# Full decoder layer plus attention layer as one hand-synchronised five-engine pipeline with bf16-split score stacks

A Trainium2 kernel in raw Bass, reviewed for correctness before it was run.

## The reference

~~~python
import numpy as np
import jax
import jax.numpy as jnp
def _softmax(x, axis=-1):
    return jax.nn.softmax(x, axis=axis)
def _gelu(x):
    return jax.nn.gelu(x, approximate=True)
def _silu(x):
    return jax.nn.silu(x)
def _sigmoid(x):
    return jax.nn.sigmoid(x)
def _layernorm(x, axis=-1, eps=1e-05):
    m = jnp.mean(x, axis=axis, keepdims=True)
    v = jnp.var(x, axis=axis, keepdims=True)
    return (x - m) / jnp.sqrt(v + eps)
def _scatter_add(tgt, idx, src, axis=0):
    return tgt.at[idx].add(src)
def _segment_sum(src, seg, n):
    return jax.ops.segment_sum(src, seg, n)
kernel_name = 'mk_xattn_seq_d2_seqx_r8_ad8e8a'
def setup_inputs(seed: int=0):
    np.random.seed(seed)
    _w = jnp.asarray
    def _rec_inputs():
        import jax
        import jax.numpy as jnp
        _rk = jax.random.key(seed)
        x = 7.22e-05 + 1 * jax.random.normal(jax.random.fold_in(_rk, 1), (16, 128, 128), jnp.float32)
        _lenS = 128 - jax.random.randint(jax.random.fold_in(_rk, 7), (16,), 0, max(1, 128 // 4) + 1, jnp.int32)
        _lenS2 = 128 - jax.random.randint(jax.random.fold_in(_rk, 8), (16,), 0, max(1, 128 // 4) + 1, jnp.int32)
        _ctx_1024P = jax.random.normal(jax.random.fold_in(_rk, 11), (16, 16, 128), jnp.float32)
        _ctx_1024c = jax.random.dirichlet(jax.random.fold_in(_rk, 511), 0.3 * jnp.ones((16,), jnp.float32), (16, 128))
        _ctx_1024t = jnp.einsum('bsk,bkd->bsd', _ctx_1024c, _ctx_1024P)
        _ctx_1024t = _ctx_1024t * jax.lax.rsqrt(jnp.mean(jnp.square(_ctx_1024t)) + 1e-12) * 0.953939
        ctx_1024 = 4.13588e-05 + 0.999923 * (_ctx_1024t + 0.3 * jax.random.normal(jax.random.fold_in(_rk, 611), (16, 128, 128), jnp.float32))
        _validS = jnp.arange(128)[None, :] < _lenS[:, None]
        _validS2 = jnp.arange(128)[None, :] < _lenS2[:, None]
        _causal = jnp.tril(jnp.ones((128, 128), dtype=bool))
        mask_Bx1x1xS2_if1 = jnp.where(jnp.ones((16, 1, 1, 128), dtype=bool), 1, 0).astype(jnp.int32)
        mask_Bx1xSxS2_if1 = jnp.where(jnp.ones((16, 1, 128, 128), dtype=bool), 1, 0).astype(jnp.int32)
        return (x, ctx_1024, mask_Bx1x1xS2_if1, mask_Bx1xSxS2_if1)
    x, ctx_1024, mask_Bx1x1xS2_if1, mask_Bx1xSxS2_if1 = _rec_inputs()
    def _L0_xattn_setup():
        import jax, jax.numpy as jnp
        import numpy as np
        D_MODEL = 128
        NUM_HEADS = 16
        D_FF = 512
        D_K = D_MODEL // NUM_HEADS
        LN_EPS = 1e-05
        def _linear(x, w, b):
            return jnp.einsum('bsd,od->bso', x, w) + b
        def _layernorm(x, g, b):
            mu = jnp.mean(x, axis=-1, keepdims=True)
            var = jnp.mean(jnp.square(x - mu), axis=-1, keepdims=True)
            return (x - mu) * jax.lax.rsqrt(var + LN_EPS) * g + b
        def _mha(q_in, kv_in, mask, wq, bq, wk, bk, wv, bv, wo, bo):
            B, Sq, _ = q_in.shape
            Sk = kv_in.shape[1]
            q = _linear(q_in, wq, bq).reshape(B, Sq, NUM_HEADS, D_K).transpose(0, 2, 1, 3)
            k = _linear(kv_in, wk, bk).reshape(B, Sk, NUM_HEADS, D_K).transpose(0, 2, 1, 3)
            v = _linear(kv_in, wv, bv).reshape(B, Sk, NUM_HEADS, D_K).transpose(0, 2, 1, 3)
            scores = jnp.einsum('bhqd,bhkd->bhqk', q, k) / jnp.sqrt(jnp.asarray(D_K, q.dtype))
            scores = jnp.where(mask == 0, jnp.asarray(-1000000000.0, scores.dtype), scores)
            attn = jax.nn.softmax(scores, axis=-1)
            out = jnp.einsum('bhqk,bhkd->bhqd', attn, v)
            out = out.transpose(0, 2, 1, 3).reshape(B, Sq, D_MODEL)
            return _linear(out, wo, bo)
        key = jax.random.key(seed)
        ks = jax.random.split(key, 24)
        B, S = (4, 256)
        s = 0.02
        d = {'tgt': jax.random.normal(ks[0], (B, S, D_MODEL), jnp.float32), 'enc_output': jax.random.normal(ks[1], (B, S, D_MODEL), jnp.float32), 'src_mask': jnp.ones((B, 1, 1, S), jnp.int32), 'tgt_mask': jnp.ones((B, 1, S, S), jnp.int32)}
        names = ['sa_wq', 'sa_wk', 'sa_wv', 'sa_wo', 'ca_wq', 'ca_wk', 'ca_wv', 'ca_wo']
        for i, n in enumerate(names):
            d[n] = jax.random.normal(ks[2 + i], (D_MODEL, D_MODEL), jnp.float32) * s
            d[n.replace('w', 'b')] = jnp.zeros((D_MODEL,), jnp.float32)
        d['ffn_w1'] = jax.random.normal(ks[10], (D_FF, D_MODEL), jnp.float32) * s
        d['ffn_b1'] = jnp.zeros((D_FF,), jnp.float32)
        d['ffn_w2'] = jax.random.normal(ks[11], (D_MODEL, D_FF), jnp.float32) * s
        d['ffn_b2'] = jnp.zeros((D_MODEL,), jnp.float32)
        for i in (1, 2, 3):
            d[f'ln{i}_g'] = jnp.ones((D_MODEL,), jnp.float32)
            d[f'ln{i}_b'] = jnp.zeros((D_MODEL,), jnp.float32)
        return d
    _L0_xattn_all = _L0_xattn_setup()
    _L0_xattn_in = {k: v for k, v in _L0_xattn_all.items() if k in ('sa_wq', 'sa_bq', 'sa_wk', 'sa_bk', 'sa_wv', 'sa_bv', 'sa_wo', 'sa_bo', 'ca_wq', 'ca_bq', 'ca_wk', 'ca_bk', 'ca_wv', 'ca_bv', 'ca_wo', 'ca_bo', 'ffn_w1', 'ffn_b1', 'ffn_w2', 'ffn_b2', 'ln1_g', 'ln1_b', 'ln2_g', 'ln2_b', 'ln3_g', 'ln3_b')}
    del _L0_xattn_all
    def _L1_xattn_setup():
        import jax, jax.numpy as jnp
        import numpy as np
        EMBED = 128
        HEADS = 16
        HEAD_DIM = EMBED // HEADS
        LN_EPS = 1e-05
        def _split_heads(x):
            B, L, _ = x.shape
            return x.reshape(B, L, HEADS, HEAD_DIM).transpose(0, 2, 1, 3)
        key = jax.random.key(seed)
        ks = jax.random.split(key, 12)
        B, LQ, LK = (2, 256, 256)
        s = 1.0 / np.sqrt(EMBED)
        inp = {'query_seq': jax.random.normal(ks[0], (B, LQ, EMBED), jnp.float32), 'key_value_seq': jax.random.normal(ks[1], (B, LK, EMBED), jnp.float32), 'prompt_size': 0, 'Wq': jax.random.normal(ks[2], (EMBED, EMBED), jnp.float32) * s, 'bq': jnp.zeros((EMBED,), jnp.float32), 'Wk': jax.random.normal(ks[3], (EMBED, EMBED), jnp.float32) * s, 'bk': jnp.zeros((EMBED,), jnp.float32), 'Wv': jax.random.normal(ks[4], (EMBED, EMBED), jnp.float32) * s, 'bv': jnp.zeros((EMBED,), jnp.float32), 'Wo': jax.random.normal(ks[5], (EMBED, EMBED), jnp.float32) * s, 'bo': jnp.zeros((EMBED,), jnp.float32), 'ln_gamma': jnp.ones((EMBED,), jnp.float32), 'ln_beta': jnp.zeros((EMBED,), jnp.float32)}
        return inp
    _L1_xattn_all = _L1_xattn_setup()
    _L1_xattn_in = {k: v for k, v in _L1_xattn_all.items() if k in ('Wq', 'bq', 'Wk', 'bk', 'Wv', 'bv', 'Wo', 'bo', 'ln_gamma', 'ln_beta')}
    del _L1_xattn_all
    return {'x': x, 'ctx_1024': ctx_1024, 'mask_Bx1x1xS2_if1': mask_Bx1x1xS2_if1, 'mask_Bx1xSxS2_if1': mask_Bx1xSxS2_if1, 'L0_xattn_sa_wq': _L0_xattn_in['sa_wq'], 'L0_xattn_sa_bq': _L0_xattn_in['sa_bq'], 'L0_xattn_sa_wk': _L0_xattn_in['sa_wk'], 'L0_xattn_sa_bk': _L0_xattn_in['sa_bk'], 'L0_xattn_sa_wv': _L0_xattn_in['sa_wv'], 'L0_xattn_sa_bv': _L0_xattn_in['sa_bv'], 'L0_xattn_sa_wo': _L0_xattn_in['sa_wo'], 'L0_xattn_sa_bo': _L0_xattn_in['sa_bo'], 'L0_xattn_ca_wq': _L0_xattn_in['ca_wq'], 'L0_xattn_ca_bq': _L0_xattn_in['ca_bq'], 'L0_xattn_ca_wk': _L0_xattn_in['ca_wk'], 'L0_xattn_ca_bk': _L0_xattn_in['ca_bk'], 'L0_xattn_ca_wv': _L0_xattn_in['ca_wv'], 'L0_xattn_ca_bv': _L0_xattn_in['ca_bv'], 'L0_xattn_ca_wo': _L0_xattn_in['ca_wo'], 'L0_xattn_ca_bo': _L0_xattn_in['ca_bo'], 'L0_xattn_ffn_w1': _L0_xattn_in['ffn_w1'], 'L0_xattn_ffn_b1': _L0_xattn_in['ffn_b1'], 'L0_xattn_ffn_w2': _L0_xattn_in['ffn_w2'], 'L0_xattn_ffn_b2': _L0_xattn_in['ffn_b2'], 'L0_xattn_ln1_g': _L0_xattn_in['ln1_g'], 'L0_xattn_ln1_b': _L0_xattn_in['ln1_b'], 'L0_xattn_ln2_g': _L0_xattn_in['ln2_g'], 'L0_xattn_ln2_b': _L0_xattn_in['ln2_b'], 'L0_xattn_ln3_g': _L0_xattn_in['ln3_g'], 'L0_xattn_ln3_b': _L0_xattn_in['ln3_b'], 'L1_xattn_Wq': _L1_xattn_in['Wq'], 'L1_xattn_bq': _L1_xattn_in['bq'], 'L1_xattn_Wk': _L1_xattn_in['Wk'], 'L1_xattn_bk': _L1_xattn_in['bk'], 'L1_xattn_Wv': _L1_xattn_in['Wv'], 'L1_xattn_bv': _L1_xattn_in['bv'], 'L1_xattn_Wo': _L1_xattn_in['Wo'], 'L1_xattn_bo': _L1_xattn_in['bo'], 'L1_xattn_ln_gamma': _L1_xattn_in['ln_gamma'], 'L1_xattn_ln_beta': _L1_xattn_in['ln_beta']}
def reference(x, ctx_1024, mask_Bx1x1xS2_if1, mask_Bx1xSxS2_if1, L0_xattn_sa_wq, L0_xattn_sa_bq, L0_xattn_sa_wk, L0_xattn_sa_bk, L0_xattn_sa_wv, L0_xattn_sa_bv, L0_xattn_sa_wo, L0_xattn_sa_bo, L0_xattn_ca_wq, L0_xattn_ca_bq, L0_xattn_ca_wk, L0_xattn_ca_bk, L0_xattn_ca_wv, L0_xattn_ca_bv, L0_xattn_ca_wo, L0_xattn_ca_bo, L0_xattn_ffn_w1, L0_xattn_ffn_b1, L0_xattn_ffn_w2, L0_xattn_ffn_b2, L0_xattn_ln1_g, L0_xattn_ln1_b, L0_xattn_ln2_g, L0_xattn_ln2_b, L0_xattn_ln3_g, L0_xattn_ln3_b, L1_xattn_Wq, L1_xattn_bq, L1_xattn_Wk, L1_xattn_bk, L1_xattn_Wv, L1_xattn_bv, L1_xattn_Wo, L1_xattn_bo, L1_xattn_ln_gamma, L1_xattn_ln_beta):
    import jax
    import jax.numpy as jnp
    def _L0_xattn_ref(tgt, enc_output, src_mask, tgt_mask, sa_wq, sa_bq, sa_wk, sa_bk, sa_wv, sa_bv, sa_wo, sa_bo, ca_wq, ca_bq, ca_wk, ca_bk, ca_wv, ca_bv, ca_wo, ca_bo, ffn_w1, ffn_b1, ffn_w2, ffn_b2, ln1_g, ln1_b, ln2_g, ln2_b, ln3_g, ln3_b):
        import jax, jax.numpy as jnp
        import numpy as np
        D_MODEL = 128
        NUM_HEADS = 16
        D_FF = 512
        D_K = D_MODEL // NUM_HEADS
        LN_EPS = 1e-05
        def _linear(x, w, b):
            return jnp.einsum('bsd,od->bso', x, w) + b
        def _layernorm(x, g, b):
            mu = jnp.mean(x, axis=-1, keepdims=True)
            var = jnp.mean(jnp.square(x - mu), axis=-1, keepdims=True)
            return (x - mu) * jax.lax.rsqrt(var + LN_EPS) * g + b
        def _mha(q_in, kv_in, mask, wq, bq, wk, bk, wv, bv, wo, bo):
            B, Sq, _ = q_in.shape
            Sk = kv_in.shape[1]
            q = _linear(q_in, wq, bq).reshape(B, Sq, NUM_HEADS, D_K).transpose(0, 2, 1, 3)
            k = _linear(kv_in, wk, bk).reshape(B, Sk, NUM_HEADS, D_K).transpose(0, 2, 1, 3)
            v = _linear(kv_in, wv, bv).reshape(B, Sk, NUM_HEADS, D_K).transpose(0, 2, 1, 3)
            scores = jnp.einsum('bhqd,bhkd->bhqk', q, k) / jnp.sqrt(jnp.asarray(D_K, q.dtype))
            scores = jnp.where(mask == 0, jnp.asarray(-1000000000.0, scores.dtype), scores)
            attn = jax.nn.softmax(scores, axis=-1)
            out = jnp.einsum('bhqk,bhkd->bhqd', attn, v)
            out = out.transpose(0, 2, 1, 3).reshape(B, Sq, D_MODEL)
            return _linear(out, wo, bo)
        t2 = _mha(tgt, tgt, tgt_mask, sa_wq, sa_bq, sa_wk, sa_bk, sa_wv, sa_bv, sa_wo, sa_bo)
        x = _layernorm(tgt + t2, ln1_g, ln1_b)
        t2 = _mha(x, enc_output, src_mask, ca_wq, ca_bq, ca_wk, ca_bk, ca_wv, ca_bv, ca_wo, ca_bo)
        x = _layernorm(x + t2, ln2_g, ln2_b)
        t2 = _linear(jax.nn.relu(_linear(x, ffn_w1, ffn_b1)), ffn_w2, ffn_b2)
        return _layernorm(x + t2, ln3_g, ln3_b)
    def _L1_xattn_ref(query_seq, key_value_seq, prompt_size, Wq, bq, Wk, bk, Wv, bv, Wo, bo, ln_gamma, ln_beta):
        import jax, jax.numpy as jnp
        import numpy as np
        EMBED = 128
        HEADS = 16
        HEAD_DIM = EMBED // HEADS
        LN_EPS = 1e-05
        def _split_heads(x):
            B, L, _ = x.shape
            return x.reshape(B, L, HEADS, HEAD_DIM).transpose(0, 2, 1, 3)
        q = _split_heads(query_seq @ Wq.T + bq)
        k = _split_heads(key_value_seq @ Wk.T + bk)
        v = _split_heads(key_value_seq @ Wv.T + bv)
        scores = jnp.einsum('bhqd,bhkd->bhqk', q, k) / np.sqrt(HEAD_DIM).astype(np.float32)
        attn = jax.nn.softmax(scores, axis=-1)
        ctx = jnp.einsum('bhqk,bhkd->bhqd', attn, v)
        B, H, LQ, Dh = ctx.shape
        ctx = ctx.transpose(0, 2, 1, 3).reshape(B, LQ, H * Dh)
        out = ctx @ Wo.T + bo
        x = out + query_seq
        mu = jnp.mean(x, axis=-1, keepdims=True)
        var = jnp.var(x, axis=-1, keepdims=True)
        return (x - mu) * jax.lax.rsqrt(var + LN_EPS) * ln_gamma + ln_beta
    x = _L0_xattn_ref(x, ctx_1024, mask_Bx1x1xS2_if1, mask_Bx1xSxS2_if1, L0_xattn_sa_wq, L0_xattn_sa_bq, L0_xattn_sa_wk, L0_xattn_sa_bk, L0_xattn_sa_wv, L0_xattn_sa_bv, L0_xattn_sa_wo, L0_xattn_sa_bo, L0_xattn_ca_wq, L0_xattn_ca_bq, L0_xattn_ca_wk, L0_xattn_ca_bk, L0_xattn_ca_wv, L0_xattn_ca_bv, L0_xattn_ca_wo, L0_xattn_ca_bo, L0_xattn_ffn_w1, L0_xattn_ffn_b1, L0_xattn_ffn_w2, L0_xattn_ffn_b2, L0_xattn_ln1_g, L0_xattn_ln1_b, L0_xattn_ln2_g, L0_xattn_ln2_b, L0_xattn_ln3_g, L0_xattn_ln3_b)
    x = _L1_xattn_ref(x, ctx_1024, 0, L1_xattn_Wq, L1_xattn_bq, L1_xattn_Wk, L1_xattn_bk, L1_xattn_Wv, L1_xattn_bv, L1_xattn_Wo, L1_xattn_bo, L1_xattn_ln_gamma, L1_xattn_ln_beta)
    return x
_drawn_inputs = setup_inputs
def setup_inputs(seed=0):
    import zlib
    import numpy as np
    out = dict(_drawn_inputs(seed))
    spreads = {'L0_xattn_sa_bq': (0.0, 0.8),
     'L0_xattn_sa_bk': (0.0, 2.0),
     'L0_xattn_sa_bv': (0.0, 0.408),
     'L0_xattn_sa_bo': (0.0, 0.1),
     'L0_xattn_ca_bq': (0.0, 2.0),
     'L0_xattn_ca_bk': (0.0, 2.0),
     'L0_xattn_ca_bv': (0.0, 0.366),
     'L0_xattn_ca_bo': (0.0, 0.1),
     'L0_xattn_ffn_b1': (0.0, 0.315),
     'L0_xattn_ffn_b2': (0.0, 0.1),
     'L0_xattn_ln1_g': (1.0, 0.2),
     'L0_xattn_ln1_b': (0.0, 0.1),
     'L0_xattn_ln2_g': (1.0, 0.2),
     'L0_xattn_ln2_b': (0.0, 0.1),
     'L0_xattn_ln3_g': (1.0, 0.2),
     'L0_xattn_ln3_b': (0.0, 0.1),
     'L1_xattn_bq': (0.0, 0.39),
     'L1_xattn_bk': (0.0, 2.0),
     'L1_xattn_bv': (0.0, 0.1),
     'L1_xattn_bo': (0.0, 0.1),
     'L1_xattn_ln_gamma': (1.0, 0.2),
     'L1_xattn_ln_beta': (0.0, 0.1)}
    factors = {'L0_xattn_sa_wq': 8.0,
     'L0_xattn_sa_wk': 8.0,
     'L0_xattn_sa_wv': 8.0,
     'L0_xattn_sa_wo': 2.789,
     'L0_xattn_ca_wq': 8.0,
     'L0_xattn_ca_wk': 8.0}
    for name, (base, spread) in spreads.items():
        noise = np.random.default_rng([zlib.crc32(name.encode()), seed]).standard_normal(out[name].shape)
        drawn = base * np.exp(spread * noise) if base else spread * noise
        out[name] = jnp.asarray(drawn.astype(out[name].dtype))
    for name, factor in factors.items():
        out[name] = (out[name] * factor).astype(out[name].dtype)
    return out
~~~

## The kernel

A first version; none has passed the check yet.

The kernel runs self-attention, cross-attention, the feed-forward block and a second attention layer for 16 batches as one software pipeline of 48 units, with explicit semaphores on all five engines. Q and K are split into three bf16 parts and stacked along the contraction axis, so one 97-row bf16 matmul yields near-fp32 scores for a pair of heads. The row maxima are transposed and loaded as extra query rows, so a second, transposed score matmul delivers already shifted logits to Exp. Group projections, feed-forward work and layer norms are slotted between the units.

~~~python
import concourse.bass as bass
from concourse import mybir
from contextlib import ExitStack
F32 = mybir.dt.float32
BF16 = mybir.dt.bfloat16
I32 = mybir.dt.int32
U32 = mybir.dt.uint32
ALU = mybir.AluOpType
ACT = mybir.ActivationFunctionType
AX = mybir.AxisListType
B, S, D, H, DK, FF = 16, 128, 128, 16, 8, 512
PAIRS = H // 2
LAYERS = 3
GB = 4
GT = GB * S
NG = B // GB
UNITS, GROUPS = LAYERS * B, LAYERS * NG
CH = H // 4
NPROD = 6
Q_PART = [0, 0, 0, 1, 1, 2]
K_PART = [0, 1, 2, 0, 1, 0]
MASK_ROW = 16 * NPROD
MAX_ROW = MASK_ROW + 1
K_SCORES = MAX_ROW
SCALE = float(1.0 / DK ** 0.5)
NEG = -float(2 ** 30)
EPS = 1e-5
STACKS = 3
PROBS = 6
WQ, WK, WV, WO, W1, W2 = 0, 3 * D, 6 * D, 9 * D, 12 * D, 12 * D + FF
WCOLS = W2 + FF
VBQ, VBK, VBV, VB1, VG, VB = 0, 3, 6, 9, 13, 16
VCOLS = 19
R_BOSA, R_G, R_B, R_BO = 0, 1, 5, 9
ROWS = 12
BK_S, BK_ST, BK_PV, BK_X, BK_G, BK_Y = 0, 2, 4, 5, 6, 7
def schedule():
    tasks = []
    for g in range(GROUPS):
        s = 4 * g
        tasks += [(s - 8, 2, "K", g), (s - 8, 3, "V", g), (s - 7, 3, "Q", g)]
        if g < NG:
            tasks += [(s - 8, 0, "A", g)]
        else:
            tasks += [(s - 7, 2, "X", g)]
        if g >= 2 * NG:
            tasks += [(s - 9, 0, "FX", g), (s - 9, 1, "H0", g), (s - 9, 2, "H1", g), (s - 9, 3, "H2", g),
                      (s - 8, 0, "H3", g), (s - 8, 1, "F2", g)]
    return sorted(tasks)
def build(nc, x_tok, x_t, ctx_t, mask_k, mask_qk, weights, vectors, rows, k_rows, q_rows, ident_in, out):
    tasks = schedule()
    index = {(kind, g): n for n, (_, _, kind, g) in enumerate(tasks)}
    at = {(slot, step): (kind, g) for slot, step, kind, g in tasks}
    first_slot, last_slot = -8, UNITS + 3
    steps = [(s, i) for s in range(first_slot, last_slot + 1) for i in range(CH)]
    ctx = ExitStack()
    with ctx:
        def sb(name, shape, dt=F32):
            return ctx.enter_context(nc.sbuf_tensor(name, shape, dt))
        def sem(name):
            return ctx.enter_context(nc.semaphore(name))
        w = sb("w", [128, WCOLS])
        vec = sb("vec", [128, VCOLS])
        row = sb("row", [128, ROWS, D])
        ident = sb("ident", [128, 128])
        identb = sb("identb", [128, 128], BF16)
        xt = sb("xt", [128, B * S])
        ct = sb("ct", [128, B * S])
        res = sb("res", [128, B, D])
        norm = sb("norm", [128, B, D])
        rsum = sb("rsum", [128, 2, GB, D])
        stat = sb("stat", [128, GB, 6])
        mv = sb("mv", [128, GB, 2])
        fstat = sb("fstat", [128, GB, 6])
        fmv = sb("fmv", [128, GB, 2])
        rstd = sb("rstd", [128, 2, GB])
        vareps = sb("vareps", [128, 2, GB])
        mhalf = sb("mhalf", [128, GB])
        xg = sb("xg", [128, GT])
        hid = sb("hid", [128, 4, GT])
        qst = [sb(f"qst{n}", [128, PAIRS, GT], BF16) for n in range(STACKS)]
        kst = [sb(f"kst{n}", [128, PAIRS, 2, GT], BF16) for n in range(STACKS)]
        vst = [sb(f"vst{n}", [128, GB, H, 32]) for n in range(STACKS)]
        full = {m: sb(f"full{m}", [128, GT]) for m in "QK"}
        rest = {m: sb(f"rest{m}", [128, GT]) for m in "QK"}
        part = {m: sb(f"part{m}", [128, 3, GT], BF16) for m in "QK"}
        probs = sb("probs", [128, PROBS, 4, S])
        qscale = sb("qscale", [128, GT])
        cscale = sb("cscale", [128, B])
        anyk = sb("anyk", [128, B], BF16)
        anyf = sb("anyf", [128, B])
        mqk = sb("mqk", [128, B, S], BF16)
        mk = sb("mk", [128, B, S], BF16)
        zrow = sb("zrow", [1, GT], BF16)
        negm = sb("negm", [128, 2, H])
        nrest = sb("nrest", [128, 2, H])
        nparts = sb("nparts", [128, 3, H], BF16)
        mt = sb("mt", [48, 2, S], BF16)
        o9 = sb("o9", [128, CH, S])
        rec = sb("rec", [128, H])
        onorm = sb("onorm", [128, D])
        onT = sb("onT", [128, S])
        fin = sb("fin", [128, 2, GB, D])
        ps = ctx.enter_context(nc.psum_tensor("ps", [128, 8, 512], F32))
        mqk_in = norm[:, :, :].bitcast(I32)
        mk_in = hid[:, :, :].bitcast(I32).rearrange("p a (b k) -> p (a b) k", k=S)
        ld_w, ld_vec, ld_row, ld_id = sem("ld_w"), sem("ld_vec"), sem("ld_row"), sem("ld_id")
        ld_x, ld_c, ld_res, ld_mqk, ld_mk = sem("ld_x"), sem("ld_c"), sem("ld_res"), sem("ld_mqk"), sem("ld_mk")
        zeroed = [sem(f"zeroed{n}") for n in range(STACKS)]
        ld_rows = [sem(f"ld_rows{n}") for n in range(STACKS)]
        stacked = [sem(f"stacked{n}") for n in range(STACKS)]
        ident_ready, const_ready, masks_ready = sem("ident_ready"), sem("const_ready"), sem("masks_ready")
        mask_step, bias_rows = sem("mask_step"), sem("bias_rows")
        g_ready, g_evac = sem("g_ready"), sem("g_evac")
        s_ready, max_done = sem("s_ready"), sem("max_done")
        nparts_step, nparts_done, mt_ready, mt_evac = sem("nparts_step"), sem("nparts_done"), sem("mt_ready"), sem("mt_evac")
        max_loaded = [sem("max_loaded0"), sem("max_loaded1")]
        st_ready, exp_done, pv_done, o9_evac = sem("st_ready"), sem("exp_done"), sem("pv_done"), sem("o9_evac")
        ox_ready, rec_done, onorm_done, ot_ready, ot_evac = (
            sem("ox_ready"), sem("rec_done"), sem("onorm_done"), sem("ot_ready"), sem("ot_evac"))
        wo_ready, resid_done, stat_done, mv_done = sem("wo_ready"), sem("resid_done"), sem("stat_done"), sem("mv_done")
        fres_done, fstat_done, fmv_done = sem("fres_done"), sem("fstat_done"), sem("fmv_done")
        vareps_done, rstd_done, norm_done, gain_done, res_done = (
            sem("vareps_done"), sem("rstd_done"), sem("norm_done"), sem("gain_done"), sem("res_done"))
        p1 = {m: sem(f"part1_{m}") for m in "QK"}
        r1 = {m: sem(f"rest_{m}") for m in "QK"}
        p2 = {m: sem(f"part2_{m}") for m in "QK"}
        p3 = {m: sem(f"part3_{m}") for m in "QK"}
        fin_ready, stored = sem("fin_ready"), [sem("stored0"), sem("stored1")]
        def dmas_before(g):
            return sum(18 + (1 if mask_dma(o) else 0) for o in range(g % STACKS, g, STACKS))
        def mask_dma(g):
            return NG <= g < 2 * NG or 2 * NG <= g < 2 * NG + STACKS
        def all_stacked(g):
            return 16 * (dmas_before(g) + 18 + (1 if mask_dma(g) else 0))
        def norm_index(layer, g):
            return norm_order.index((layer, g))
        norm_order = []
        for s, i in steps:
            u = s - 3
            if i == 2 and 0 <= u < UNITS and u % 4 == 3:
                norm_order.append((u // B, (u // 4) % NG))
            if i == 3 and at.get((s, 1), ("", 0))[0] == "F2":
                norm_order.append(("F", at[(s, 1)][1] % NG))
        res_order = [(0, g) for g in range(NG)]
        for layer, g in norm_order:
            if layer != 2:
                res_order.append(({0: 1, 1: "F", "F": 2}[layer], g))
        source = {1: 0, 2: "F"}
        block = ctx.enter_context(nc.Block())
        @block.sync
        def _(sp):
            sp.dma_start(xt[:, :], x_t).then_inc(ld_x, 16)
            sp.dma_start(w[:, :], weights).then_inc(ld_w, 16)
            sp.dma_start(vec[:, :], vectors).then_inc(ld_vec, 16)
            sp.dma_start(ident[:, :], ident_in).then_inc(ld_id, 16)
            sp.dma_start(mqk_in, mask_qk.rearrange("b q k -> q b k")).then_inc(ld_mqk, 16)
            for n in range(STACKS):
                sp.wait_ge(zeroed[n], 2)
                sp.dma_start(kst[n][MASK_ROW:128, :, :, :], k_rows).then_inc(ld_rows[n], 16)
                sp.dma_start(qst[n][MASK_ROW:128, :, :], q_rows).then_inc(ld_rows[n], 16)
                if n == 0:
                    sp.dma_start(res[:, :, :], x_tok.rearrange("b t d -> t b d")).then_inc(ld_res, 16)
                    sp.dma_start(row[:, :, :], rows.partition_broadcast(128)).then_inc(ld_row, 16)
                if n == 1:
                    sp.dma_start(ct[:, :], ctx_t).then_inc(ld_c, 16)
                    sp.dma_start(mk_in, mask_k.partition_broadcast(128)).then_inc(ld_mk, 16)
            def stack_free(g):
                if g >= STACKS:
                    sp.wait_ge(st_ready, 4 * CH * (g - STACKS + 1))
                else:
                    sp.wait_ge(ld_rows[g], 32)
            def stack_k(g, c):
                for a in range(2):
                    sp.dma_start(kst[g % STACKS][16 * c + 8 * a:16 * c + 8 * a + 8, :, a, :],
                                 part["K"][64 * a:64 * a + 64, K_PART[c], :]).then_inc(stacked[g % STACKS], 16)
            def stack_q(g, c):
                sp.dma_start(qst[g % STACKS][16 * c:16 * c + 16, :, :],
                             part["Q"][:, Q_PART[c], :]).then_inc(stacked[g % STACKS], 16)
            for s, i in steps:
                if i == 2 and 0 <= s + 1 < UNITS:
                    u = s + 1
                    g, b = u // 4, u % 4
                    sp.wait_ge(mt_evac, u + 1)
                    sp.dma_start(qst[g % STACKS][MAX_ROW:MAX_ROW + 6, :, b * S:(b + 1) * S],
                                 mt[:, u % 2, :]).then_inc(max_loaded[u % 2], 16)
                if (s + 7) % 4 == 0 and i == 3 or (s + 6) % 4 == 0 and i < 3:
                    g, n = ((s + 7) // 4, 0) if i == 3 else ((s + 6) // 4, i + 1)
                    if 0 <= g < GROUPS and n < 3:
                        if n == 0:
                            stack_free(g)
                            sp.wait_ge(p3["K"], g + 1)
                            if mask_dma(g):
                                src = zrow[0:1, :]
                                if g < 2 * NG:
                                    sp.wait_ge(bias_rows, 1)
                                    src = mk[0:1, :, :].rearrange("p b k -> p (b k)")[:, (g % NG) * GT:(g % NG + 1) * GT]
                                sp.dma_start(kst[g % STACKS][MASK_ROW:MASK_ROW + 1, :, :, :].rearrange("o p a t -> o (p a) t"),
                                             src.unsqueeze(1).to_broadcast([1, 2 * PAIRS, GT])).then_inc(stacked[g % STACKS], 16)
                        stack_k(g, 2 * n)
                        stack_k(g, 2 * n + 1)
                if (s + 5) % 4 == 0 and i < 3:
                    g = (s + 5) // 4
                    if 0 <= g < GROUPS:
                        if i == 0:
                            sp.wait_ge(p3["Q"], g + 1)
                        stack_q(g, 2 * i)
                        stack_q(g, 2 * i + 1)
                if i == 3 and 0 <= s - 3 and s - 3 < UNITS and s - 3 >= 2 * B and (s - 3) % 4 == 3:
                    g = (s - 3 - 2 * B) // 4
                    sp.wait_ge(fin_ready, g + 1)
                    sp.dma_start(out[GB * g:GB * g + GB].rearrange("b t d -> t b d"),
                                 fin[:, g % 2, :, :]).then_inc(stored[g % 2], 16)
            sp.wait_ge(stored[0], 16 * (NG // 2))
            sp.wait_ge(stored[1], 16 * (NG // 2))
        @block.tensor
        def _(pe):
            mm = nc.tensor.matmul
            def scores(u, i):
                g, b, n = u // 4, u % 4, CH * u + i
                q, k, tok = qst[g % STACKS], kst[g % STACKS], slice(b * S, (b + 1) * S)
                if b == 0 and i == 0:
                    pe.wait_ge(stacked[g % STACKS], all_stacked(g))
                    if g < STACKS:
                        pe.wait_ge(ld_rows[g], 32)
                if n >= 2:
                    pe.wait_ge(max_done, n - 1)
                bank = ps[:, BK_S + n % 2, :]
                masked = u < B
                if masked:
                    if n == 0:
                        pe.wait_ge(masks_ready, 1)
                        pe.wait_ge(ident_ready, 1)
                    mm(bank.rearrange("p (h k) -> p h k", h=4), identb[:, :],
                       mqk[:, u, :].unsqueeze(1).to_broadcast([128, 4, S]), start=True, stop=False, skip_group_check=True)
                for j in range(2):
                    p = 2 * i + j
                    last = mm(bank[:, 256 * j:256 * j + 256].rearrange("p (a k) -> p a k", a=2), q[0:K_SCORES, p, tok],
                              k[0:K_SCORES, p, :, tok], start=not masked, stop=True, skip_group_check=True)
                last.then_inc(s_ready, 1)
            def shifted_scores(u, i):
                g, b, n = u // 4, u % 4, CH * u + i
                q, k, tok = qst[g % STACKS], kst[g % STACKS], slice(b * S, (b + 1) * S)
                if i == 0:
                    pe.wait_ge(max_loaded[u % 2], 16 * (u // 2 + 1))
                if n >= 2:
                    pe.wait_ge(exp_done, n - 1)
                bank = ps[:, BK_ST + n % 2, :]
                masked = u < B
                if masked:
                    mm(bank.rearrange("p (h q) -> p h q", h=4), mqk[:, u, :],
                       identb[:, :].unsqueeze(1).to_broadcast([128, 4, S]), start=True, stop=False, skip_group_check=True)
                for c in range(4):
                    p, a = 2 * i + c // 2, c % 2
                    last = mm(bank[:, c * S:(c + 1) * S], k[:, p, a, tok], q[:, p, tok],
                              start=not masked, stop=True, skip_group_check=True)
                last.then_inc(st_ready, 1)
            def values(n):
                u, i = n // CH, n % CH
                g, b = u // 4, u % 4
                pe.wait_ge(exp_done, n + 1)
                if i == 0:
                    if b == 0:
                        pe.wait_ge(g_evac, index["V", g] + 1)
                    if u > 0:
                        pe.wait_ge(o9_evac, u)
                    else:
                        pe.wait_ge(const_ready, 1)
                for c in range(4):
                    last = mm(ps[32 * c:32 * c + 32, BK_PV, i * S:(i + 1) * S], vst[g % STACKS][:, b, 4 * i + c, :],
                              probs[:, n % PROBS, c, :], start=True, stop=True, tile_position=(0, 32 * c))
                last.then_inc(pv_done, 1)
            def transposed_rows(source_rows, g, n):
                pe.wait_ge(norm_done, n + 1)
                for b in range(GB):
                    last = nc.tensor.transpose(ps[:, BK_G, b * S:(b + 1) * S], source_rows[:, GB * (g % NG) + b, :], ident[:, :])
                return last
            def group_task(kind, g):
                layer, gg = g // NG, g % NG
                n = index[kind, g]
                if n > 0:
                    pe.wait_ge(g_evac, n)
                bank = ps[:, BK_G, :]
                ctxs = xt if layer == 0 else ct
                tok = slice(gg * GT, (gg + 1) * GT)
                if kind in "KV" and g == NG:
                    pe.wait_ge(ld_c, 16)
                if kind == "A":
                    pe.wait_ge(mask_step, 2)
                    pe.wait_ge(ident_ready, 1)
                    for b in range(GB):
                        last = mm(bank[:, b * S:(b + 1) * S], anyk[:, GB * gg + b:GB * gg + b + 1].to_broadcast([128, 128]),
                                  identb[:, :], start=True, stop=True)
                elif kind == "K":
                    if g == 0:
                        pe.wait_ge(ld_w, 16)
                        pe.wait_ge(ld_x, 16)
                    last = mm(bank, w[:, WK + layer * D:WK + (layer + 1) * D], ctxs[:, tok], start=True, stop=True)
                elif kind == "V":
                    for b in range(GB):
                        last = mm(bank[:, b * D:(b + 1) * D], ctxs[:, (GB * gg + b) * S:(GB * gg + b + 1) * S],
                                  w[:, WV + layer * D:WV + (layer + 1) * D], start=True, stop=True)
                elif kind == "Q":
                    if layer > 0:
                        pe.wait_ge(g_evac, index["X", g] + 1)
                    src = xt[:, tok] if layer == 0 else xg[:, :]
                    last = mm(bank, w[:, WQ + layer * D:WQ + (layer + 1) * D], src, start=True, stop=True)
                elif kind == "X":
                    last = transposed_rows(norm, g, norm_index(source[layer], gg))
                elif kind == "FX":
                    last = transposed_rows(norm, g, norm_index(1, gg))
                elif kind[0] == "H":
                    j = int(kind[1])
                    pe.wait_ge(g_evac, index["FX", g] + 1)
                    last = mm(bank, w[:, W1 + j * 128:W1 + (j + 1) * 128], xg[:, :], start=True, stop=True)
                else:
                    pe.wait_ge(g_evac, index["H3", g] + 1)
                    for b in range(GB):
                        for j in range(4):
                            last = mm(bank[:, b * D:(b + 1) * D], hid[:, j, b * S:(b + 1) * S],
                                      w[:, W2 + j * D:W2 + (j + 1) * D], start=j == 0, stop=j == 3)
                last.then_inc(g_ready, 1)
            for s, i in steps:
                if (s, i) in at:
                    group_task(*at[s, i])
                if 0 <= s + 2 < UNITS:
                    scores(s + 2, i)
                if 0 <= s < UNITS:
                    shifted_scores(s, i)
                n = CH * s + i - 2
                if 0 <= n < CH * UNITS:
                    values(n)
                if i == 1 and 0 <= s + 1 < UNITS:
                    u = s + 1
                    pe.wait_ge(nparts_done, u + 1)
                    if u > 1:
                        pe.wait_ge(onorm_done, u - 1)
                    if u == 0:
                        pe.wait_ge(ident_ready, 1)
                    nc.tensor.transpose(ps[0:48, BK_X, 0:S // 2].bitcast(BF16), nparts[:, :, :].rearrange("p n h -> p (n h)"),
                                        identb[:, :]).then_inc(mt_ready, 1)
                if i == 3 and 0 <= s - 1 < UNITS:
                    u = s - 1
                    pe.wait_ge(o9_evac, u + 1)
                    pe.wait_ge(mt_evac, min(u + 3, UNITS))
                    if u == 0:
                        pe.wait_ge(ld_id, 16)
                    for j in range(CH):
                        last = nc.tensor.transpose(ps[:, BK_X, j * S:(j + 1) * S], o9[:, j, :], ident[:, :])
                    last.then_inc(ox_ready, 1)
                if i == 1 and 0 <= s - 2 < UNITS:
                    u = s - 2
                    pe.wait_ge(onorm_done, u + 1)
                    if u > 0:
                        pe.wait_ge(resid_done, u)
                    nc.tensor.transpose(ps[:, BK_Y, 0:S], onorm[:, :], ident[:, :]).then_inc(ot_ready, 1)
                if i == 3 and 0 <= s - 2 < UNITS:
                    u = s - 2
                    layer = u // B
                    pe.wait_ge(ot_evac, u + 1)
                    mm(ps[:, BK_Y, S:2 * S], onT[:, :], w[:, WO + layer * D:WO + (layer + 1) * D],
                       start=True, stop=True).then_inc(wo_ready, 1)
        @block.scalar
        def _(act):
            def evacuate(kind, g):
                layer, gg, n = g // NG, g % NG, index[kind, g]
                bank = ps[:, BK_G, :]
                if kind in ("Q", "F2"):
                    return
                act.wait_ge(g_ready, n + 1)
                if kind == "A":
                    if g > 0:
                        act.wait_ge(g_evac, index["Q", g - 1] + 1)
                    i_ = nc.scalar.activation(qscale[:, :], bank, ACT.Copy, scale=SCALE)
                elif kind == "K":
                    if g == 0:
                        act.wait_ge(ld_vec, 16)
                    else:
                        act.wait_ge(r1["K"], g)
                    i_ = nc.scalar.activation(full["K"][:, :], bank, ACT.Identity, bias=vec[:, VBK + layer:VBK + layer + 1])
                elif kind == "V":
                    if g >= STACKS:
                        act.wait_ge(pv_done, 4 * CH * (g - STACKS + 1))
                    if g == 0:
                        act.wait_ge(const_ready, 1)
                    i_ = nc.scalar.activation(vst[g % STACKS][:, :, :, 0:DK].rearrange("p b h d -> p (b h) d"),
                                              bank.rearrange("p (n d) -> p n d", d=DK), ACT.Copy)
                elif kind in ("X", "FX"):
                    m = 1 if kind == "FX" else (0 if layer == 1 else 2)
                    i_ = nc.scalar.activation(xg[:, :], bank, ACT.Identity, scale=vec[:, VG + m:VG + m + 1],
                                              bias=vec[:, VB + m:VB + m + 1])
                else:
                    j = int(kind[1])
                    i_ = nc.scalar.activation(hid[:, j, :], bank, ACT.Relu, bias=vec[:, VB1 + j:VB1 + j + 1])
                i_.then_inc(g_evac, 1)
            for s, i in steps:
                if i == 2 and 0 <= s - 1 < UNITS:
                    u = s - 1
                    act.wait_ge(pv_done, CH * (u + 1))
                    if u > 0:
                        act.wait_ge(ox_ready, u)
                    nc.scalar.activation(o9[:, :, :].rearrange("p c q -> p (c q)"), ps[:, BK_PV, :], ACT.Copy).then_inc(o9_evac, 1)
                if 0 <= s < UNITS:
                    n = CH * s + i
                    act.wait_ge(st_ready, n + 1)
                    if n >= PROBS:
                        act.wait_ge(pv_done, n - PROBS + 1)
                    nc.scalar.activation(probs[:, n % PROBS, :, :].rearrange("p h q -> p (h q)"),
                                         ps[:, BK_ST + n % 2, :], ACT.Exp).then_inc(exp_done, 1)
                if (s, i) in at:
                    evacuate(*at[s, i])
                if i == 1 and 0 <= s + 1 < UNITS:
                    u = s + 1
                    act.wait_ge(mt_ready, u + 1)
                    if u >= 2:
                        act.wait_ge(max_loaded[u % 2], 16 * (u // 2))
                    nc.scalar.activation(mt[:, u % 2, :], ps[0:48, BK_X, 0:S // 2].bitcast(BF16), ACT.Copy).then_inc(mt_evac, 1)
                if i == 2 and 0 <= s - 2 < UNITS:
                    u = s - 2
                    act.wait_ge(ot_ready, u + 1)
                    if u > 0:
                        act.wait_ge(wo_ready, u)
                    nc.scalar.activation(onT[:, :], ps[:, BK_Y, 0:S], ACT.Identity,
                                         bias=vec[:, VBV + u // B:VBV + u // B + 1]).then_inc(ot_evac, 1)
        @block.vector
        def _(dve):
            v = nc.vector
            v.memset(kst[0][:, :, :, :].rearrange("p n a t -> p (n a t)").bitcast(U32), 0).then_inc(zeroed[0], 1)
            v.memset(qst[0][:, :, :].rearrange("p n t -> p (n t)").bitcast(U32), 0).then_inc(zeroed[0], 1)
            dve.wait_ge(ld_id, 16)
            v.tensor_copy(identb[:, :], ident[:, :]).then_inc(ident_ready, 1)
            dve.wait_ge(ld_mqk, 16)
            v.tensor_scalar(mqk[:, :, :], mqk_in, 0.0, NEG, ALU.is_equal, ALU.mult).then_inc(masks_ready, 1)
            dve.wait_ge(masks_ready, 1)
            v.tensor_reduce(anyf[:, :], mqk[:, :, :], AX.X, ALU.max).then_inc(mask_step, 1)
            dve.wait_ge(mask_step, 1)
            v.tensor_scalar(anyk[:, :], anyf[:, :], 0.0, None, ALU.is_ge).then_inc(mask_step, 1)
            def key_mask():
                dve.wait_ge(ld_mk, 16)
                v.tensor_scalar(mk[:, :, :], mk_in, 0.0, NEG, ALU.is_equal, ALU.mult).then_inc(bias_rows, 1)
                dve.wait_ge(bias_rows, 1)
                dve.wait_ge(mask_step, 2)
                v.tensor_reduce(anyf[:, :], mk[:, :, :], AX.X, ALU.max).then_inc(mask_step, 1)
                dve.wait_ge(mask_step, 3)
                v.tensor_scalar(cscale[:, :], anyf[:, :], 0.0, SCALE, ALU.is_ge, ALU.mult).then_inc(mask_step, 1)
            def normalize(n, sums, stats, group):
                dve.wait_ge(rstd_done, n + 1)
                for b in range(GB):
                    last = v.tensor_scalar(norm[:, GB * group + b, :], sums[:, b, :], stats[:, b, 0:1],
                                           rstd[:, n % 2, b:b + 1], ALU.subtract, ALU.mult)
                last.then_inc(norm_done, 1)
            def first_part(m, g):
                if m == "K":
                    dve.wait_ge(g_evac, index["K", g] + 1)
                else:
                    dve.wait_ge(g_evac, index["Q", g] + 1)
                if g > 0:
                    dve.wait_ge(stacked[(g - 1) % STACKS], all_stacked(g - 1))
                v.tensor_copy(part[m][:, 0, :], full[m][:, :]).then_inc(p1[m], 1)
            def second_part(m, g):
                dve.wait_ge(r1[m], g + 1)
                v.tensor_copy(part[m][:, 1, :], rest[m][:, :]).then_inc(p2[m], 1)
            for s, i in steps:
                if 0 <= s + 2 < UNITS:
                    u = s + 2
                    n = CH * u + i
                    dve.wait_ge(s_ready, n + 1)
                    if i == 0 and u >= 2:
                        dve.wait_ge(nparts_done, u - 1)
                    v.tensor_reduce(negm[:, u % 2, 4 * i:4 * i + 4], ps[:, BK_S + n % 2, :].rearrange("p (h k) -> p h k", h=4),
                                    AX.X, ALU.max, negate=True).then_inc(max_done, 1)
                if i == 0 and 0 <= s - 2 < UNITS:
                    u = s - 2
                    view = ps[:, BK_X, :].rearrange("p (h e) -> p h e", e=32)
                    dve.wait_ge(ox_ready, u + 1)
                    v.reciprocal(rec[:, :].unsqueeze(2), view[:, :, DK:DK + 1]).then_inc(rec_done, 1)
                    dve.wait_ge(rec_done, u + 1)
                    if u > 0:
                        dve.wait_ge(ot_ready, u)
                    v.tensor_tensor(onorm[:, :].rearrange("p (h d) -> p h d", d=DK), view[:, :, 0:DK],
                                    rec[:, :].unsqueeze(2).to_broadcast([128, H, DK]), ALU.mult).then_inc(onorm_done, 1)
                if i == 0 and 0 <= s - 3 < UNITS:
                    u = s - 3
                    g, b = u // 4, u % 4
                    dve.wait_ge(wo_ready, u + 1)
                    if b == 0:
                        dve.wait_ge(res_done, res_order.index((u // B, g % NG)) + 1)
                    v.tensor_tensor(rsum[:, 0, b, :], ps[:, BK_Y, S:2 * S], res[:, GB * (g % NG) + b, :], ALU.add)\
                        .then_inc(resid_done, 1)
                    dve.wait_ge(resid_done, u + 1)
                    v.bn_stats(stat[:, b, :], rsum[:, 0, b, :]).then_inc(stat_done, 1)
                    dve.wait_ge(stat_done, u + 1)
                    v.bn_aggr(mv[:, b, :], stat[:, b, :]).then_inc(mv_done, 1)
                if i == 2 and 0 <= s - 3 < UNITS and (s - 3) % 4 == 3:
                    u = s - 3
                    layer, gg = u // B, (u // 4) % NG
                    dve.wait_ge(mv_done, u + 1)
                    if layer == 0 and gg == 0:
                        dve.wait_ge(masks_ready, 1)
                    if layer > 0:
                        before = ("F" if layer == 2 else layer - 1, gg)
                        dve.wait_ge(gain_done, norm_order.index(before) + 2)
                    normalize(norm_index(layer, gg), rsum[:, 0, :, :], mv, gg)
                kind, g = at.get((s, i), ("", 0))
                if kind == "Q":
                    layer = g // NG
                    dve.wait_ge(g_ready, index["Q", g] + 1)
                    if g > 0:
                        dve.wait_ge(r1["Q"], g)
                    bank = ps[:, BK_G, :]
                    bias = vec[:, VBQ + layer:VBQ + layer + 1]
                    if g == 0:
                        dve.wait_ge(ld_vec, 16)
                    if layer == 0:
                        dve.wait_ge(g_evac, index["A", g] + 1)
                        i_ = v.scalar_tensor_tensor(full["Q"][:, :], bank, bias, qscale[:, :], ALU.add, ALU.mult)
                    elif layer == 1:
                        if g == NG:
                            dve.wait_ge(mask_step, 4)
                        i_ = v.scalar_tensor_tensor(
                            full["Q"][:, :].rearrange("p (b t) -> p b t", b=GB), bank.rearrange("p (b t) -> p b t", b=GB), bias,
                            cscale[:, GB * (g % NG):GB * (g % NG) + GB].unsqueeze(2).to_broadcast([128, GB, S]), ALU.add, ALU.mult)
                    else:
                        i_ = v.tensor_scalar(full["Q"][:, :], bank, bias, SCALE, ALU.add, ALU.mult)
                    i_.then_inc(g_evac, 1)
                if kind == "F2":
                    gg, n = g % NG, g - 2 * NG
                    dve.wait_ge(g_ready, index["F2", g] + 1)
                    dve.wait_ge(res_done, res_order.index(("F", gg)) + 1)
                    v.tensor_tensor(rsum[:, 1, :, :].rearrange("p b d -> p (b d)"), ps[:, BK_G, :],
                                    res[:, GB * gg:GB * gg + GB, :].rearrange("p b d -> p (b d)"), ALU.add).then_inc(g_evac, 1)
                    dve.wait_ge(g_evac, index["F2", g] + 1)
                    for b in range(GB):
                        last = v.bn_stats(fstat[:, b, :], rsum[:, 1, b, :])
                    last.then_inc(fstat_done, 1)
                    dve.wait_ge(fstat_done, n + 1)
                    for b in range(GB):
                        last = v.bn_aggr(fmv[:, b, :], fstat[:, b, :])
                    last.then_inc(fmv_done, 1)
                if i == 3 and at.get((s, 1), ("", 0))[0] == "F2":
                    g = at[s, 1][1]
                    dve.wait_ge(gain_done, norm_index(1, g % NG) + 2)
                    dve.wait_ge(fmv_done, g - 2 * NG + 1)
                    normalize(norm_index("F", g % NG), rsum[:, 1, :, :], fmv, g % NG)
                for m, slot, step, do in (("K", 8, 3, first_part), ("K", 7, 1, second_part),
                                          ("Q", 6, 0, first_part), ("Q", 6, 2, second_part)):
                    if i == step and (s + slot) % 4 == 0 and 0 <= (s + slot) // 4 < GROUPS:
                        do(m, (s + slot) // 4)
                if s == -1 and i == 0:
                    key_mask()
        @block.gpsimd
        def _(pool):
            gp = nc.gpsimd
            for n in range(STACKS):
                last = gp.memset(vst[n][:, :, :, DK:32].rearrange("p b h d -> p (b h) d"), 1.0)
                if n == 0:
                    gp.memset(mhalf[:, :], -0.5)
                    gp.memset(zrow[:, :], 0.0)
                if n > 0:
                    gp.memset(kst[n][:, :, :, :].rearrange("p n a t -> p (n a t)").bitcast(U32), 0).then_inc(zeroed[n], 1)
                    gp.memset(qst[n][:, :, :].rearrange("p n t -> p (n t)").bitcast(U32), 0).then_inc(zeroed[n], 1)
            last.then_inc(const_ready, 1)
            def gain_row(j):
                return row[:, R_G + j, :].unsqueeze(1).to_broadcast([128, GB, D])
            def offset_row(j):
                return row[:, R_B + j, :].unsqueeze(1).to_broadcast([128, GB, D])
            pool.wait_ge(ld_row, 16)
            for j in range(3):
                last = gp.tensor_tensor(row[:, R_B + j, :], row[:, R_B + j, :], row[:, R_BO + j, :], ALU.add)
            last.then_inc(gain_done, 1)
            pool.wait_ge(ld_res, 16)
            for g in range(NG):
                gp.tensor_tensor(res[:, GB * g:GB * g + GB, :], res[:, GB * g:GB * g + GB, :],
                                 row[:, R_BOSA, :].unsqueeze(1).to_broadcast([128, GB, D]), ALU.add).then_inc(res_done, 1)
            def deviation(n, stats):
                if n > 1:
                    pool.wait_ge(norm_done, n - 1)
                gp.tensor_scalar(vareps[:, n % 2, :].unsqueeze(2), stats[:, :, 1:2], EPS, None, ALU.add).then_inc(vareps_done, 1)
                pool.wait_ge(vareps_done, n + 1)
                gp.tensor_tensor(rstd[:, n % 2, :], vareps[:, n % 2, :], mhalf[:, :], ALU.pow).then_inc(rstd_done, 1)
            def affine(n, layer, gg):
                j = {0: 0, 1: 1, "F": 2, 2: 3}[layer]
                pool.wait_ge(norm_done, n + 1)
                if layer == 2:
                    dst = fin[:, gg % 2, :, :]
                    if gg >= 2:
                        pool.wait_ge(stored[gg % 2], 16 * (gg // 2))
                else:
                    dst = res[:, GB * gg:GB * gg + GB, :]
                gp.tensor_tensor(dst, norm[:, GB * gg:GB * gg + GB, :], gain_row(j), ALU.mult).then_inc(gain_done, 1)
                pool.wait_ge(gain_done, n + 2)
                gp.tensor_tensor(dst, dst, offset_row(j), ALU.add).then_inc(fin_ready if layer == 2 else res_done, 1)
            for s, i in steps:
                if i == 0 and 0 <= s + 1 < UNITS:
                    u = s + 1
                    heads = negm[:, u % 2, :].rearrange("p (n a) -> p a n", a=2)
                    left = nrest[:, u % 2, :].rearrange("p (a n) -> p a n", a=2)
                    pt = [nparts[:, n, :].rearrange("p (a n) -> p a n", a=2) for n in range(3)]
                    pool.wait_ge(max_done, CH * (u + 1))
                    if u > 0:
                        pool.wait_ge(mt_ready, u)
                    gp.tensor_copy(pt[0], heads).then_inc(nparts_step, 1)
                    pool.wait_ge(nparts_step, 3 * u + 1)
                    gp.tensor_tensor(left, heads, pt[0], ALU.subtract).then_inc(nparts_step, 1)
                    pool.wait_ge(nparts_step, 3 * u + 2)
                    gp.tensor_copy(pt[1], left).then_inc(nparts_step, 1)
                    pool.wait_ge(nparts_step, 3 * u + 3)
                    gp.tensor_tensor(pt[2], left, pt[1], ALU.subtract).then_inc(nparts_done, 1)
                if i == 0 and 0 <= s - 3 < UNITS and (s - 3) % 4 == 3:
                    u = s - 3
                    pool.wait_ge(mv_done, u + 1)
                    deviation(norm_index(u // B, (u // 4) % NG), mv)
                if i == 1 and at.get((s, 1), ("", 0))[0] == "F2":
                    g = at[s, 1][1]
                    pool.wait_ge(fmv_done, g - 2 * NG + 1)
                    deviation(norm_index("F", g % NG), fmv)
                if i == 2 and 0 <= s - 3 < UNITS and (s - 3) % 4 == 3:
                    u = s - 3
                    affine(norm_index(u // B, (u // 4) % NG), u // B, (u // 4) % NG)
                if i == 3 and at.get((s, 1), ("", 0))[0] == "F2":
                    g = at[s, 1][1]
                    affine(norm_index("F", g % NG), "F", g % NG)
                for m, slot, step in (("K", 8, 3), ("Q", 6, 0)):
                    if i == step and (s + slot) % 4 == 0 and 0 <= (s + slot) // 4 < GROUPS:
                        g = (s + slot) // 4
                        pool.wait_ge(p1[m], g + 1)
                        if g > 0:
                            pool.wait_ge(p2[m], g)
                            pool.wait_ge(p3[m], g)
                        gp.tensor_tensor(rest[m][:, :], full[m][:, :], part[m][:, 0, :], ALU.subtract).then_inc(r1[m], 1)
                for m, slot, step in (("K", 7, 1), ("Q", 6, 2)):
                    if i == step and (s + slot) % 4 == 0 and 0 <= (s + slot) // 4 < GROUPS:
                        g = (s + slot) // 4
                        pool.wait_ge(p2[m], g + 1)
                        gp.tensor_tensor(part[m][:, 2, :], rest[m][:, :], part[m][:, 1, :], ALU.subtract).then_inc(p3[m], 1)
def kernel(**inputs):
    import ml_dtypes as _ml
    import numpy as _np
    import concourse.bacc as _bacc
    from concourse import mybir as _mybir
    from concourse.bass_utils import run_bass_kernel_spmd as _run
    a = {k: _np.asarray(v) for k, v in inputs.items()}
    def to_rows(wt):
        return wt.reshape(PAIRS, 2, DK, D).transpose(3, 1, 2, 0).reshape(D, D)
    def to_col(bias):
        return bias.reshape(PAIRS, 2, DK).transpose(1, 2, 0).reshape(D, 1)
    att = [("L0_xattn_sa_w", "L0_xattn_sa_b"), ("L0_xattn_ca_w", "L0_xattn_ca_b"), ("L1_xattn_W", "L1_xattn_b")]
    weights = _np.concatenate(
        [to_rows(a[wn + "q"]) for wn, _ in att] + [to_rows(a[wn + "k"]) for wn, _ in att]
        + [a[wn + "v"].T for wn, _ in att] + [a[wn + "o"].T for wn, _ in att]
        + [a["L0_xattn_ffn_w1"].T]
        + [a["L0_xattn_ffn_w2"].T.reshape(4, 128, D).transpose(1, 0, 2).reshape(128, FF)], axis=1)
    vectors = _np.concatenate(
        [to_col(a[bn + "q"]) for _, bn in att] + [to_col(a[bn + "k"]) for _, bn in att]
        + [a[bn + "v"].reshape(D, 1) for _, bn in att]
        + [a["L0_xattn_ffn_b1"].reshape(4, 128).T]
        + [a[f"L0_xattn_ln{n}_g"].reshape(D, 1) for n in (1, 2, 3)]
        + [a[f"L0_xattn_ln{n}_b"].reshape(D, 1) for n in (1, 2, 3)], axis=1)
    rows = _np.stack(
        [a["L0_xattn_sa_bo"]] + [a[f"L0_xattn_ln{n}_g"] for n in (1, 2, 3)] + [a["L1_xattn_ln_gamma"]]
        + [a[f"L0_xattn_ln{n}_b"] for n in (1, 2, 3)] + [a["L1_xattn_ln_beta"]]
        + [a["L0_xattn_ca_bo"], a["L0_xattn_ffn_b2"], a["L1_xattn_bo"]])
    k_rows = _np.zeros((32, PAIRS, 2, GT), _ml.bfloat16)
    for n in range(3):
        for h in range(2):
            k_rows[1 + 2 * n + h, :, h, :] = 1
    q_rows = _np.zeros((32, PAIRS, GT), _ml.bfloat16)
    q_rows[0] = 1
    arrays = {
        "x_tok": a["x"], "x_t": a["x"].transpose(2, 0, 1).reshape(D, B * S),
        "ctx_t": a["ctx_1024"].transpose(2, 0, 1).reshape(D, B * S),
        "mask_k": a["mask_Bx1x1xS2_if1"].reshape(B, S), "mask_qk": a["mask_Bx1xSxS2_if1"].reshape(B, S, S),
        "weights": weights, "vectors": vectors, "rows": rows, "k_rows": k_rows, "q_rows": q_rows,
        "ident": _np.eye(128, dtype=_np.float32),
    }
    arrays = {k: _np.ascontiguousarray(v) for k, v in arrays.items()}
    nc = _bacc.Bacc("TRN2", target_bir_lowering=False, num_devices=1)
    args = [nc.dram_tensor("in_" + k, v.shape, _mybir.dt.from_np(v.dtype), kind="ExternalInput").ap() for k, v in arrays.items()]
    args.append(nc.dram_tensor("out_0", (B, S, D), _mybir.dt.float32, kind="ExternalOutput").ap())
    build(nc, *args)
    r = _run(nc, [{"in_" + k: v for k, v in arrays.items()}], core_ids=[0])
    return r.results[0]["out_0"]
~~~

## The check

The check is the build for the chip, then a run in the instruction-level simulator with its race detector on. The run must end, and the outputs must be finite and agree with the reference within bounds. The ways it can end:

A. it passes
B. a data race: two accesses to the same memory (SBUF, PSUM or DRAM) that nothing orders, a PSUM bank conflict among them
C. a semaphore race: a wait that different increments can meet, or an increment or clear that is not ordered with a wait and can change what the wait sees
D. deadlock or hang: instructions wait on each other for ever, whether the build finds the cycle, the simulator stops, or the run times out
E. NaN or inf turns up in an output or on the way
F. wrong values: finite, but they differ from the reference by more than the check allows
G. a read of memory that was never written or still holds another tile's data, or an access out of bounds
H. the build refuses the kernel: no space, an operand or instruction that the hardware rules do not allow, or a check of the builder such as low-precision accumulation
I. the chip stops the program with an error

## The review, before the run

**PSUM bank 5 (`BK_X`), the riskiest place.** Two PE products share it: the transposed maxima (`mt`, read by ACT) and the transposed outputs (`ox`, read by DVE).

- PE issues `mt` for unit u at slot u-1, step 1 (`u = s + 1`).
- PE issues `ox` for unit u at slot u+1, step 3 (`u = s - 1`).
- DVE produces `onorm` for unit u at slot u+2, step 0, after `dve.wait_ge(ox_ready, u + 1)`.

Before `mt`, PE executes `if u > 1: pe.wait_ge(onorm_done, u - 1)`. The first trip that takes the branch is slot 1, step 1, with u = 2, and it needs `onorm_done >= 1`. Only unit 0's `onorm` gives that increment, and it needs `ox_ready >= 1`. That comes from PE at slot 1, step 3, two steps later in PE's own program.

No other instruction increments `onorm_done` or `ox_ready`. PE therefore waits on something that only its own later instruction can release.

In general the latest `ox` before `mt` for u belongs to unit u-3, so only u-2 `onorm` increments can exist there. The wait asks for u-1. The mirror wait, `pe.wait_ge(mt_evac, min(u + 3, UNITS))`, is counted correctly.

**Does PE reach that point?**
- Slot -1 and slot 0 `mt` (u = 0, 1) skip the branch.
- `scores(3, 1)`, `shifted_scores(1, 1)` and `values(3)` have producers that have already run.
- `nparts_done >= 3` is met by Pool at slot 1, step 0.

PE then stops. ACT stops on `mt_ready >= 3`, DVE on the `s_ready` of `scores(3, 2)`, and SP on `mt_evac >= 3`.

**Checked and found safe up to that point:**
- `BK_G`: each task waits `g_evac >= n`, and each evacuation waits `g_ready >= n + 1`. ACT and DVE increments therefore alternate in one fixed order.
- `BK_S` and `BK_ST`: two banks each, guarded by `max_done >= n - 1` and `exp_done >= n - 1`.
- `mt` for u = 1 overwriting u = 0: `shifted_scores(0, 0)` waited on `max_loaded[0]`, whose DMA followed `mt_evac >= 1`.
- `stacked`: 12 K, 6 Q and an optional mask DMA give 18 or 19 per group, as `all_stacked` counts. `stack_free` stops group g+3 from mixing its increments with group g's.
- `max_loaded`: one DMA outstanding per parity, because ACT waits for the previous load before it rewrites `mt`.
- `part`, `rest`, `full`: the p1, r1, p2, p3 chain plus the `stacked` wait in `first_part` closes every reuse.
- `zeroed`, then `ld_rows`, then the stack DMAs orders the memset, the constant rows and the data. Rows 103 to 127 are written with zeros, so no NaN enters.
- `const_ready` sits on the last `vst` memset and covers the earlier ones by Pool order.
- Aliases: `norm` as `mqk_in` is read long before normalisation. `hid` as `mk_in` is read at slot -1.
- PSUM accumulation: the masked groups use one `start=True` over the whole bank and then accumulate. Unmasked score writes with `start=True` never accumulate afterwards. This agrees with the zero-region rule on the PSUM page of the Trainium skill.

**Space.** SBUF comes to about 209,100 bytes per partition, below the roughly 208 KiB (212,992 bytes) that the skill's SBUF page gives. Semaphores number about 65.

**Layouts.** Partition 64a + 8d + p of a projection maps to stack row 16c + 8a + d, pair p. The maxima order (part, a, pair) matches rows 97 + 2n + a. The DMA reshapes such as [64, 512] into [8, 8, 512] preserve row-major order. Whether the builder accepts unequal shapes there is the only build doubt.

**Numerics.** Six split products, an exact power-of-two mask bias and the max carried in three bf16 parts are adequate.

Least trust: the `onorm_done` wait ahead of the maxima transpose.

Chances: A 2%, B 2%, C 1%, D 89%, E 0.5%, F 1%, G 0.5%, H 3.5%, I 0.5%.

Forecast: D.

## The result

The version deadlocked.

~~~text
DeadlockException: Deadlock detected!
simulate(): machine quiescent with 25 timeline(s) still parked — deadlock:
  core 0 I-117: parked on SemWait { wait: SyncWait { sync_type: semaphore, id: 130, ant_name: Some("mt_evac"), wait_mode: sem_ge_imm, wait_value: Some(3), wait_reg: None }, receive_overhead_ns: 0 }
  core 0 I-4239: parked on SemWait { wait: SyncWait { sync_type: semaphore, id: 129, ant_name: Some("mt_ready"), wait_mode: sem_ge_imm, wait_value: Some(3), wait_reg: None }, receive_overhead_ns: 4 }
  core 0 I-5414: parked on SemWait { wait: SyncWait { sync_type: semaphore, id: 125, ant_name: Some("s_ready"), wait_mode: sem_ge_imm, wait_value: Some(15), wait_reg: None }, receive_overhead_ns: 7 }
  core 0 I-5416: parked on DeviceAcquire { device: Engine { engine: DVE, component: WAIT_STAGE }, role: OTHER, parts: DeviceParts { mask: 65535, mode: 0 } }
  core 0 I-5419: parked on DeviceAcquire { device: Engine { engine: DVE, component: WAIT_STAGE }, role: OTHER, parts: DeviceParts { mask: 65535, mode: 0 } }
  core 0 I-611: parked on DeviceAcquire { device: Engine { engine: PE, component: WAIT_STAGE }, role: OTHER, parts: DeviceParts { mask: 65535, mode: 0 } }
  core 0 I-611: parked on SemWait { wait: SyncWait { sync_type: semaphore, id: 139, ant_name: Some("onorm_done"), wait_mode: sem_ge_imm, wait_value: Some(1), wait_reg: None }, receive_overhead_ns: 29 }
  core 0 I-613: parked on DeviceAcquire { device: Engine { engine: PE, component: WAIT_STAGE }, role: OTHER, parts: DeviceParts { mask: 65535, mode: 0 } }
  core 0 I-614: parked on DeviceAcquire { device: Engine { engine: PE, component: WAIT_STAGE }, role: OTHER, parts: DeviceParts { mask: 65535, mode: 0 } }
  core 0 I-615: parked on DeviceAcquire { device: Engine { engine: PE, component: WAIT_STAGE }, role: OTHER, parts: DeviceParts { mask: 65535, mode: 0 } }
  core 0 I-617: parked on DeviceAcquire { device: Engine { engine: PE, component: WAIT_STAGE }, role: OTHER, parts: DeviceParts { mask: 65535, mode: 0 } }
  core 0 I-618: parked on DeviceAcquire { device: Engine { engine: PE, component: WAIT_STAGE }, role: OTHER, parts: DeviceParts { mask: 65535, mode: 0 } }
  core 0 I-619: parked on DeviceAcquire { device: Engine { engine: PE, component: WAIT_STAGE }, role: OTHER, parts: DeviceParts { mask: 65535, mode: 0 } }
  core 0 I-620: parked on DeviceAcquire { device: Engine { engine: PE, component: WAIT_STAGE }, role: OTHER, parts: DeviceParts { mask: 65535, mode: 0 } }
[cut]
~~~

## The repair

A later version passed the same check. Against the failing version:

~~~diff
--- before.py
+++ after.py
@@ -333,8 +333,8 @@
                 if i == 1 and 0 <= s + 1 < UNITS:
                     u = s + 1
                     pe.wait_ge(nparts_done, u + 1)
-                    if u > 1:
-                        pe.wait_ge(onorm_done, u - 1)
+                    if u > 2:
+                        pe.wait_ge(onorm_done, u - 2)
                     if u == 0:
                         pe.wait_ge(ident_ready, 1)
                     nc.tensor.transpose(ps[0:48, BK_X, 0:S // 2].bitcast(BF16), nparts[:, :, :].rearrange("p n h -> p (n h)"),
~~~

## Why

**Places in code order.** Both parties sit in the TensorE program, inside `for s, i in steps:`.

- The waiter is the maxima transpose, under `if i == 1 and 0 <= s + 1 < UNITS:` with `u = s + 1`. Unit u runs at slot u-1, step 1. Before it stand `if u > 1:` and `pe.wait_ge(onorm_done, u - 1)`.
- The holder is the output transpose, under `if i == 3 and 0 <= s - 1 < UNITS:` with `u = s - 1`. Unit u runs at slot u+1, step 3, and increments `ox_ready`.
- Between them stands VectorE, which at slot u+2, step 0 waits `dve.wait_ge(ox_ready, u + 1)` and then gives `onorm_done` its one increment for unit u.

**The arithmetic.** The branch is first taken at slot 1, step 1, with u = 2, and asks for `onorm_done` >= 1. That increment belongs to unit 0. Unit 0's output transpose is at slot 1, step 3, two steps later in the same TensorE program. So TensorE waits for VectorE, and VectorE's increment depends on an instruction TensorE has not yet reached.

In general, the last output transpose ahead of the maxima transpose for u is that of unit u-3, at slot u-2, step 3. At most u-2 increments can exist there, and the wait asks for u-1.

**The message.** I-611 is parked on `onorm_done` with value 1. That value alone would also fit the wait `pe.wait_ge(onorm_done, u + 1)` ahead of the onorm transpose for unit 0, at slot 2, step 1. The other lines exclude that one:

- `mt_ready` value 3 is ScalarE's wait for unit 2, so the maxima transpose of unit 2 never ran.
- `mt_evac` value 3 is the sync engine's wait for the same unit, one stage downstream.
- `s_ready` value 15 is n = 14, which is `scores(3, 2)`. TensorE issues it at slot 1, step 2, just after the blocked place.

Apart from I-611's own, the PE and DVE entries on `WAIT_STAGE` fit instructions queued behind the parked ones.

**The repair.** It changes two lines, and both concern this wait. `pe.wait_ge(onorm_done, u - 2)` asks for units 0 to u-3. VectorE reaches unit u-3 at slot u-1, step 0, and the TensorE work it waits for in that step, up to this increment, was issued before slot u-1, step 1: the output transpose of u-3, the onorm transpose of u-4, and `scores(u + 1, 0)`.

`if u > 2:` skips unit 2, which has no earlier output transpose to protect. With u - 2 in place, leaving `u > 1` would only add a wait for zero at unit 2. That variant was not run.

This is a cure and does not merely silence the check. The wait must keep the maxima transpose from overwriting `BK_X` while VectorE still reads the previous output transpose there. That transpose is unit u-3's, and u-2 increments mean exactly that VectorE has finished it. The mirror wait `pe.wait_ge(mt_evac, min(u + 3, UNITS))` is unchanged.

**Not settled.** The report is cut after 14 entries of 25, so Pool's place is not seen. By the code it should stand at slot 2, step 0, waiting for `max_done` 16, which VectorE cannot give.

## On a chip

Yes, a chip would hang as well: the needed increment depends on a later instruction of the same TensorE program. This rests on the code, on "TensorE: Matmul & The Clock Gate" in the Trainium skill, by which only weight loads are pulled ahead and matmuls keep program order, and on its "Debugging Trainium Hangs", which lists an unsatisfiable set of semaphore waits among the causes of a hang. No chip run is shown.

## The review in hindsight

The review was right in letter and in cause. The deciding step was to give both users of `BK_X` a slot and step in one engine's program, and then to evaluate the first trip that takes the branch: "The first trip that takes the branch is slot 1, step 1, with u = 2, and it needs `onorm_done >= 1`." It then followed that increment back to TensorE at slot 1, step 3.

It also stated the general count, "only u-2 `onorm` increments can exist there. The wait asks for u-1." The repair uses precisely that number.

It checked that TensorE really gets as far as the wait, and it predicted three other stops: ACT on `mt_ready >= 3`, DVE on the `s_ready` of `scores(3, 2)`, SP on `mt_evac >= 3`. The report shows all three, with `s_ready` at 15 for that score. Its judgement that the mirror wait is counted correctly is supported too, since the passing version leaves that line alone. No real flaw shows.

## What to carry to other kernels

When two stages of a software pipeline share one PSUM bank, write down the slot and step of each on the issuing engine, and find which trip of the other stage last precedes the wait in program order. Check that the wait counts every reader of exactly that trip. Where one engine issues both stages and the reader gives one increment per trip, as here, one more than that asks for work the same engine has still to issue, and the engine stops for ever. Evaluate such a guard with numbers on the first trip that takes its branch.
